# A change to a kernel

A Trainium2 kernel in Tile for eight cores. Each change is traced through the code before it is run; then its result is given, and at the end why.

## The inputs

From the reference program:

~~~python
kernel_name = 'mk_sandwich_d1_jaxref_r8_d1d55c'
~~~

The reference program's inputs, by name, type and shape, before any split over the cores:

~~~text
L0_attn_x: bfloat16 [4, 1024, 128]
L0_attn_W_dq: bfloat16 [128, 32]
L0_attn_W_uq: bfloat16 [32, 128]
L0_attn_W_dkv: bfloat16 [128, 32]
L0_attn_W_uk: bfloat16 [32, 128]
L0_attn_W_uv: bfloat16 [32, 128]
L0_attn_W_o: bfloat16 [128, 128]
L0_ffn_wqkv: bfloat16 [2, 128, 1536]
L0_ffn_q_scale: bfloat16 [2, 64]
L0_ffn_k_scale: bfloat16 [2, 64]
L0_ffn_wo: bfloat16 [2, 512, 128]
L0_ffn_ln_g: bfloat16 [2, 128]
L0_ffn_ln_b: bfloat16 [2, 128]
L0_ffn_w1: bfloat16 [2, 128, 682]
L0_ffn_b1: bfloat16 [2, 682]
L0_ffn_w2: bfloat16 [2, 341, 128]
L0_ffn_b2: bfloat16 [2, 128]
~~~

## The kernel

This version passes the check below.

~~~python
import ml_dtypes
import numpy as np
import concourse.bass as bass
from concourse import mybir
BF = mybir.dt.bfloat16
F32 = mybir.dt.float32
ACT = mybir.ActivationFunctionType
ALU = mybir.AluOpType
S = 1024
T = 580
BASE1 = 448
NEG = -1e30
CHUNKS = [(0, 256), (256, 324)]
def input_shard_spec():
    return {
        "L0_attn_x": (("core_a", "core_b"), None, None),
        "L0_attn_W_uq": (None, "hbm"),
        "L0_attn_W_uk": (None, "hbm"),
        "L0_attn_W_uv": (None, "hbm"),
    }
def _tables():
    D = 64
    half_idx = np.arange(0, D, 2, dtype=np.float64)
    inv = 1.0 / 10000.0 ** (half_idx / D)
    base = (half_idx + 0.4 * D) / (1.4 * D)
    out = np.zeros((2, 4, 128, T), np.float64)
    for h in range(2):
        t = np.arange(T) + h * BASE1
        f = inv[:, None] * t[None, :]
        power = (t - 512) / 32.0
        sc = base[:, None] ** power[None, :]
        c, s = np.cos(f), np.sin(f)
        cq = np.concatenate([c * sc, c * sc], 0)
        sq = np.concatenate([-s * sc, s * sc], 0)
        ck = np.concatenate([c / sc, c / sc], 0)
        sk = np.concatenate([-s / sc, s / sc], 0)
        for i, a in enumerate((cq, sq, ck, sk)):
            out[h, i] = np.concatenate([a, a], 0)
    return out.astype(ml_dtypes.bfloat16)
def _consts():
    ident = np.eye(128)
    r = np.arange(64)[:, None]
    q = np.arange(64)[None, :]
    cur = np.where(q >= r, 0.0, NEG)
    prev = np.where(r >= q, 0.0, NEG)
    none = np.full((64, 64), NEG)
    ev, od, ev0 = np.concatenate([cur, prev]), np.concatenate([prev, cur]), np.concatenate([cur, none])
    rep = lambda m: np.tile(m[:, None, :], (1, 4, 1)).reshape(128, 256)
    mask = np.concatenate([rep(ev), rep(od)], 1)
    mask0 = np.concatenate([rep(ev0), rep(od)], 1)
    k = np.arange(128)[:, None]
    tri = np.where(k <= np.arange(128)[None, :], 1.0, 0.0)
    selg = np.zeros((128, 256))
    selg[:64, 14] = 1
    selg[64:, 15] = 1
    etop = np.zeros((128, 128))
    etop[:64, :64] = np.eye(64)
    ebot = ident - etop
    onesp = np.zeros((128, 4, 32))
    for a in range(4):
        onesp[:, a, 8 * a:8 * a + 8] = 1
    c = np.concatenate([ident, tri, onesp.reshape(128, 128), np.zeros((128, 128)), etop, ebot, np.ones((128, 128)), mask, mask0, selg], 1)
    selb = np.zeros((128, 8, 128))
    for t in range(8):
        selb[2 * t, t, :64] = 1
        selb[2 * t + 1, t, 64:] = 1
    return c.astype(ml_dtypes.bfloat16), selb.reshape(128, 1024).astype(ml_dtypes.bfloat16)
def kernel(tc, ins, outs):
    nc = tc.nc
    out = outs[0]
    g = {k.replace("L0_attn_", "a_").replace("L0_ffn_", "f_"): v for k, v in ins.items()}
    PE, DVE, AC, PL, SP = nc.tensor, nc.vector, nc.scalar, nc.gpsimd, nc.sync
    mm = PE.matmul
    pid = nc.partition_id()
    half = pid % 2
    tab_np = _tables()
    cst_np, selb_np = _consts()
    tab_d = nc.inline_tensor(tab_np, name="ropetab")
    cst_d = nc.inline_tensor(cst_np, name="cst")
    selb_d = nc.inline_tensor(selb_np, name="selbt")
    x = g["a_x"]
    BLK = [(b * 128, min(128, T - b * 128)) for b in range(5)]
    import contextlib
    st = contextlib.ExitStack()
    with st:
        cp = st.enter_context(tc.sbuf_pool(name="const", bufs=1))
        wk = st.enter_context(tc.sbuf_pool(name="work", bufs=3))
        sm = st.enter_context(tc.sbuf_pool(name="small", bufs=4))
        def ct(shape, name, dt=BF):
            return cp.tile(shape, dt, name=name)
        st1 = contextlib.ExitStack()
        p1 = st1.enter_context(tc.sbuf_pool(name="attn", bufs=1))
        def ct1(shape, name, dt=BF):
            return p1.tile(shape, dt, name=name)
        xall = ct1([128, 8, 128], "xall")
        SP.dma_start(out=xall[:, 0:4, :], in_=x[0, 0:512, :].rearrange("(b p) c -> p b c", p=128))
        wd = ct1([128, 64], "wd")
        AC.dma_start(out=wd[:, 0:32], in_=g["a_W_dq"][:, :])
        AC.dma_start(out=wd[:, 32:64], in_=g["a_W_dkv"][:, :])
        cst = ct([128, cst_np.shape[1]], "cst")
        SP.dma_start(out=cst[:, 0:512], in_=cst_d[:, 0:512])
        wu = ct1([64, 64], "wu")
        AC.dma_start(out=wu[0:32, :], in_=g["a_W_uq"][:, :])
        AC.dma_start(out=wu[32:64, :], in_=g["a_W_uk"][:, :])
        wuv = ct1([64, 64], "wuv")
        AC.dma_start(out=wuv[32:64, :], in_=g["a_W_uv"][:, :])
        SP.dma_start(out=xall[:, 4:8, :], in_=x[0, 512:1024, :].rearrange("(b p) c -> p b c", p=128))
        cs_ = lambda i: cst[:, 128 * i:128 * i + 128]
        ident, tri, zer, etop, ebot, ones = cs_(0), cs_(1), cs_(3), cs_(4), cs_(5), cs_(6)
        onesp = cs_(2).rearrange("p (t c) -> p t c", c=32)
        tri2 = tri.unsqueeze(1).to_broadcast([128, 2, 128])
        maskA, mask0, selg = cst[:, 896:1408], cst[:, 1408:1920], cst[:, 1920:2176]
        eps = ct([128, 1], "eps", F32)
        DVE.memset(eps[:], 1e-5)
        zf = ct([128, 512], "zf")
        DVE.memset(zf[:], 0)
        wup = ct1([64, 2, 128], "wup")
        DVE.memset(wup[:], 0)
        VP = ct1([128, 8, 8, 32], "VP")
        PL.memset(VP[:, 0:4], 0)
        PL.memset(VP[:, 4:8], 0)
        for p0 in (0, 32):
            w_ = wu[p0:p0 + 32, :].rearrange("p (a j d) -> p a j d", a=2, d=8)
            A_ = wup[p0:p0 + 32, 0, :].rearrange("p (j s) -> p j s", s=32)
            B_ = wup[p0:p0 + 32, 1, :].rearrange("p (j s) -> p j s", s=32)
            DVE.tensor_copy(out=A_[:, :, 0:8], in_=w_[:, 0, :, :])
            DVE.tensor_copy(out=B_[:, 2:4, 0:8], in_=w_[:, 1, 0:2, :])
            DVE.tensor_copy(out=B_[:, 0:2, 0:8], in_=w_[:, 1, 2:4, :])
        def rstd_of(mv, n, m=128):
            r = sm.tile([128, 8], F32, name="rstd")
            AC.activation(out=r[0:m, 0:n], in_=mv[0:m, 0:n, 1], func=ACT.Ln, bias=eps[0:m, :])
            AC.activation(out=r[0:m, 0:n], in_=r[0:m, 0:n], func=ACT.Exp, scale=-0.5)
            return r
        def stats(src, mv, i, m):
            bs = sm.tile([128, 6], F32, name="bnst")
            DVE.bn_stats(out=bs[0:m, :], in_=src)
            DVE.bn_aggr(out=mv[0:m, i, :], in_=bs[0:m, :])
        def lnorm_block(src, m, dst, mv, r, i):
            DVE.tensor_scalar(out=dst, in0=src, scalar1=mv[0:m, i, 0:1], scalar2=r[0:m, i:i + 1], op0=ALU.subtract, op1=ALU.mult)
        AC.preload_act_table_set("natural_log_exp_and_others")
        SL = 1028
        QT = ct1([128, 2, S], "QT")
        KT = ct1([128, 2, S], "KT")
        every = ct([64, 8, SL], "every")
        OT = ct([64, SL], "OT")
        xnT = ct1([128, S], "xnT")
        cT = ct1([64, S], "cT")
        DVE.memset(OT[:, S:SL], 0)
        def load_rest():
            L = {}
            L["xown"] = xown = ct([128, 5, 128], "xown")
            SP.dma_start(out=xown[:, 0:4, :], in_=x[0, bass.ds(half * BASE1, 512), :].rearrange("(b p) c -> p b c", p=128))
            SP.dma_start(out=xown[0:64, 4, :], in_=x[0, bass.ds(half * BASE1 + 512, 64), :])
            SP.dma_start(out=xown[64:68, 4, :], in_=x[0, 576:580, :])
            L["woa"] = woa = ct([64, 2, 128], "woa")
            SP.dma_start(out=woa[:], in_=g["a_W_o"][:, :].rearrange("(r p) c -> p r c", p=64))
            SP.dma_start(out=cst[:, 512:2176], in_=cst_d[:, 512:2176])
            L["selb"] = ct([128, 1024], "selb")
            SP.dma_start(out=L["selb"][:], in_=selb_d[:, :])
            qk4 = ct([4, 64], "qk4")
            SP.dma_start(out=qk4[0:2, :], in_=g["f_q_scale"][:, :])
            SP.dma_start(out=qk4[2:4, :], in_=g["f_k_scale"][:, :])
            vec6 = ct([6, 128], "vec6")
            SP.dma_start(out=vec6[0:2, :], in_=g["f_ln_g"][:, :])
            SP.dma_start(out=vec6[2:4, :], in_=g["f_ln_b"][:, :])
            SP.dma_start(out=vec6[4:6, :], in_=g["f_b2"][:, :])
            b1r = ct([2, 682], "b1r")
            SP.dma_start(out=b1r[:], in_=g["f_b1"][:, :])
            tabs = ct([128, 4, T], "tabs")
            SP.dma_start(out=tabs[:], in_=tab_d[bass.ds(half, 1), :, :, :].rearrange("o k p t -> p (o k) t"))
            for nm, shp in (("wq", [128, 1536]), ("wsw", [128, 16, 2, 32]), ("wo", [128, 4, 128]), ("w1", [128, 682]), ("w2", [114, 3, 128])):
                L[nm] = [ct(shp, f"{nm}{l}") for l in range(2)]
            for l in range(2):
                SP.dma_start(out=L["wq"][l][:], in_=g["f_wqkv"][l, :, :])
                wv_ = L["wq"][l][:, 0:1024].rearrange("p (h two d) -> p h two d", two=2, d=32)
                PL.tensor_copy(out=L["wsw"][l][:, :, 0, :], in_=wv_[:, :, 1, :])
                PL.tensor_copy(out=L["wsw"][l][:, :, 1, :], in_=wv_[:, :, 0, :])
                SP.dma_start(out=L["wo"][l][:], in_=g["f_wo"][l, :, :].rearrange("(c p) n -> p c n", p=128))
                SP.dma_start(out=L["w1"][l][:], in_=g["f_w1"][l, :, :])
                SP.dma_start(out=L["w2"][l][0:114, 0:2, :], in_=g["f_w2"][l, 0:228, :].rearrange("(c p) n -> p c n", p=114))
                SP.dma_start(out=L["w2"][l][0:113, 2, :], in_=g["f_w2"][l, 228:341, :])
                SP.dma_start(out=L["w2"][l][113:114, 2, :], in_=g["f_b2"][l:l + 1, :])
            svd = ct([4, 2, 2, 64], "svd")
            for r in range(2):
                DVE.tensor_copy(out=svd[:, 0, r, :], in_=qk4[:])
                DVE.tensor_copy(out=svd[:, 1, r, 0:32], in_=qk4[:, 32:64])
                DVE.tensor_copy(out=svd[:, 1, r, 32:64], in_=qk4[:, 0:32])
            vp = pgt([128, 64])
            mm(vp[:, 0:4], lhsT=svd[:, 0, :, :].rearrange("p r d -> p (r d)"), rhs=ident[0:4, 0:4], start=True, stop=True)
            mm(vp[:, 4:8], lhsT=svd[:, 1, :, :].rearrange("p r d -> p (r d)"), rhs=ident[0:4, 0:4], start=True, stop=True)
            mm(vp[:, 8:14], lhsT=vec6[:], rhs=ident[0:6, 0:6], start=True, stop=True)
            i = 14
            for h2 in range(2):
                for (o_, n_) in HC:
                    mm(vp[0:n_, i:i + 2], lhsT=b1r[:, 341 * h2 + o_:341 * h2 + o_ + n_], rhs=ident[0:2, 0:2], start=True, stop=True)
                    i += 2
            vt_ = ct([128, 32], "vecT", F32)
            DVE.tensor_copy(out=vt_[:, 0:14], in_=vp[:, 0:14])
            DVE.tensor_copy(out=vt_[0:113, 14:26], in_=vp[0:113, 14:26])
            DVE.tensor_copy(out=vt_[96:114, 14:18], in_=vp[96:114, 14:18])
            DVE.tensor_copy(out=vt_[96:114, 20:24], in_=vp[96:114, 20:24])
            L["col"] = lambda i: vt_[:, i:i + 1]
            L["tabl"] = [ct([128, 4, T], "tabl0"), tabs]
            for l in range(2):
                for i, c_ in enumerate((l, 4 + l, 2 + l, 6 + l)):
                    DVE.tensor_scalar(out=L["tabl"][l][:, i, :], in0=tabs[:, i, :], scalar1=vt_[:, c_:c_ + 1], scalar2=None, op0=ALU.mult)
            return L
        HC = [(0, 114), (114, 114), (228, 113)]
        cc_ctx = []
        with tc.psum_pool(name="ps1", bufs=1) as ps1:
            def spt(shape=[128, 2, 512], dt=F32):
                return ps1.tile(shape, dt, name="sp", bufs=3)
            def pgt(shape=[128, 512], dt=F32):
                return ps1.tile(shape, dt, name="pg", bufs=1)
            def stats4(hb):
                mv = sm.tile([128, 4, 2], F32, name="mv1")
                for b in range(4):
                    stats(xall[:, 4 * hb + b, :], mv, b, 128)
                return mv, rstd_of(mv, 4)
            def norm4(hb, mv, r):
                xn = p1.tile([128, 4, 128], BF, name="xn", bufs=2)
                for b in range(4):
                    lnorm_block(xall[:, 4 * hb + b, :], 128, xn[:, b, :], mv, r, b)
                return xn
            def vcopy(hb, vp_):
                for a in range(2):
                    for j in range(4):
                        DVE.tensor_copy(out=VP[:, 4 * hb:4 * hb + 4, 4 * a + j, 8 * j:8 * j + 8], in_=vp_[:, :, 32 * a + 8 * j:32 * a + 8 * j + 8])
            def vmm(hb, vp_):
                for b in range(4):
                    mm(vp_[:, b, :], lhsT=cT[32:64, 512 * hb + 128 * b:512 * hb + 128 * b + 128], rhs=wuv[32:64, :], start=True, stop=True)
            def side1():
                cs = slice(512, 1024)
                mv, r = stats4(1)
                yield
                xn = norm4(1, mv, r)
                yield
                tp = pgt([128, 512], BF)
                for b in range(4):
                    PE.transpose(tp[:, 128 * b:128 * b + 128], xn[:, b, :], ident)
                DVE.tensor_copy(out=xnT[:, cs], in_=tp[:])
                yield
                cps = pgt([64, 512])
                mm(cps[:], lhsT=wd[:], rhs=xnT[:, cs], start=True, stop=True)
                DVE.tensor_copy(out=cT[:, cs], in_=cps[:])
                yield
                for ab in range(2):
                    for p0, dst in ((0, QT), (32, KT)):
                        pp = pgt()
                        mm(pp[:], lhsT=wup[p0:p0 + 32, ab, :], rhs=cT[p0:p0 + 32, cs], start=True, stop=True)
                        DVE.tensor_copy(out=dst[:, ab, cs], in_=pp[:])
                        yield
                vp_ = pgt([128, 4, 64])
                vmm(1, vp_)
                vcopy(1, vp_)
                yield
            def attn1(qc, od, side):
                units = []
                nkb = 4 * (qc + 1)
                for kb in range(nkb):
                    q0 = max(0, 128 * kb - 512 * qc)
                    n = 512 - q0
                    if n > 256:
                        for j in range(4):
                            units.append((kb, [(0, 0, 0, j), (1, 0, 1, j)], n, q0))
                    else:
                        for r in (0, 2):
                            units.append((kb, [(0, 0, 0, r), (1, 0, 0, r + 1), (0, 1, 1, (r + 2) % 4), (1, 1, 1, (r + 3) % 4)], n, q0))
                sps, pts = {}, {}
                def do_s(i):
                    kb, hs, n, q0 = units[i]
                    sp = spt()
                    if True:
                        for bk, jj, ab, j in hs:
                            rt = (j + 2 * ab) % 4
                            rr = slice(32 * rt, 32 * rt + 32)
                            mm(sp[:, bk, jj * n:jj * n + n], lhsT=KT[rr, ab, 128 * kb:128 * kb + 128], rhs=QT[rr, ab, 512 * qc + q0:512 * qc + 512], start=True, stop=True, tile_position=(32 * rt, 0))
                    nj = len(hs) // 2
                    nn = n * nj
                    pt = p1.tile([128, 2, 512], BF, name="pt", bufs=4)
                    AC.activation(out=pt[:, :, 0:nn], in_=sp[:, :, 0:nn], func=ACT.Exp, scale=float(1.0 / np.sqrt(8.0)))
                    if kb >= 4 * qc:
                        for jj in range(nj):
                            v = pt[:, :, jj * n:jj * n + 128]
                            DVE.tensor_tensor(out=v, in0=v, in1=tri2, op=ALU.mult)
                    pts[i] = pt
                def do_pv(i):
                    kb, hs, n, q0 = units[i]
                    pt = pts.pop(i)
                    seen = set()
                    for bk, jj, ab, j in hs:
                        fl = dict(start=(i == 0), stop=(i == len(units) - 1 and (len(hs) == 2 or bk == 1)))
                        rhs = pt[:, bk, jj * n:jj * n + n]
                        mm(od[32 * ab:32 * ab + 32, q0:512], lhsT=VP[:, kb, 4 * ab + j, :], rhs=rhs, tile_position=(0, 32 * ab), **fl)
                        mm(od[64 + 32 * ab:96 + 32 * ab, q0:512], lhsT=onesp[:, j, :], rhs=rhs, tile_position=(0, 64 + 32 * ab), **fl)
                    if i < len(units) - 1:
                        mm(od[0:32, 384:512], lhsT=zf[:, 0:32], rhs=zf[:, 0:128], start=False, stop=False, skip_group_check=True, tile_position=(0, 0))
                N = len(units)
                for i in range(min(3, N)):
                    do_s(i)
                for i in range(N):
                    do_pv(i)
                    if i + 3 < N:
                        do_s(i + 3)
                    if side is not None:
                        next(side, None)
            def norm_out(qc, od):
                ld = p1.tile([64, 512], F32, name="ld", bufs=2)
                AC.activation(out=ld[:], in_=od[64:128, :], func=ACT.Ln)
                AC.activation(out=ld[:], in_=ld[:], func=ACT.Exp, scale=-1.0)
                DVE.tensor_tensor(out=OT[:, 512 * qc:512 * qc + 512], in0=od[0:64, :], in1=ld[:], op=ALU.mult)
            with tc.manual_schedule(engines={mybir.EngineType.PE}):
                wf = ps1.tile([128, 512], F32, name="od", bufs=1)
                def fill(k, n=512):
                    for _ in range(k):
                        mm(wf[:, 0:n], lhsT=zf[:, 0:128], rhs=zf[:, 0:n], start=True, stop=True)
                mv, r = stats4(0)
                xn = norm4(0, mv, r)
                tp = spt([128, 512], BF)
                cs = slice(0, 512)
                fill(13)
                for b in range(4):
                    PE.transpose(tp[:, 128 * b:128 * b + 128], xn[:, b, :], ident)
                    fill(1, 256)
                DVE.tensor_copy(out=xnT[:, cs], in_=tp[:])
                fill(2)
                cps = spt([64, 512])
                mm(cps[:], lhsT=wd[:], rhs=xnT[:, cs], start=True, stop=True)
                DVE.tensor_copy(out=cT[:, cs], in_=cps[:])
                fill(3)
                for ab in range(2):
                    for p0, dst in ((0, QT), (32, KT)):
                        pp = spt([128, 512])
                        mm(pp[:], lhsT=wup[p0:p0 + 32, ab, :], rhs=cT[p0:p0 + 32, cs], start=True, stop=True)
                        e = DVE.tensor_copy if p0 == 0 else AC.copy
                        e(out=dst[:, ab, cs], in_=pp[:])
                    fill(2)
                vp_ = pgt([128, 4, 64])
                vmm(0, vp_)
                vcopy(0, vp_)
                fill(2)
                od0 = ps1.tile([128, 512], F32, name="od", bufs=1)
                attn1(0, od0, side1())
                norm_out(0, od0)
                L = load_rest()
                od1 = pgt()
                attn1(1, od1, None)
                norm_out(1, od1)
        with tc.collective(replica_groups=[list(range(8))], shared_outs=[every[:]], sems=2) as cc:
            i0 = cc.remote_dma_broadcast_einops(every[:, :, 0:512], OT[:, 0:512], remote_sem=cc.sems[0], repeat="R p f -> S p R f")
            i1 = cc.remote_dma_broadcast_einops(every[:, :, 512:SL], OT[:, 512:SL], remote_sem=cc.sems[1], repeat="R p f -> S p R f")
            cc.wait_inc(cc.sems[0], i0, acquire=[every[:, :, 0:512]])
            cc.wait_inc(cc.sems[1], i1, acquire=[every[:, :, 512:SL]])
        st1.close()
        p2 = st.enter_context(tc.sbuf_pool(name="layers", bufs=1))
        def ct2(shape, name, dt=BF):
            return p2.tile(shape, dt, name=name)
        xown, woa, selb, b2r, col = L["xown"], L["woa"], L["selb"], None, L["col"]
        wq, wsw, wo, w1, w2, tabl = (L[k] for k in ("wq", "wsw", "wo", "w1", "w2", "tabl"))
        lng = lambda l: col(8 + l)
        lnb = lambda l: col(10 + l)
        b2c = lambda l: col(12 + l)
        b1 = lambda l, i, n: col(14 + 2 * i + l)[0:n, :]
        ps = st.enter_context(tc.psum_pool(name="ps2", bufs=1))
        def pst(shape, dt=F32, name="mm", bufs=5):
            return ps.tile(shape, dt, name=name, bufs=bufs)
        XS = [ct2([128, 64 + T + 2], f"XS{l}") for l in range(2)]
        kT = [ct2([128, 4, 64 + T], f"kT{l}") for l in range(2)]
        qT = [ct2([128, 4, T], f"qT{l}") for l in range(2)]
        VO = [ct2([128, 5, 512], f"VO{l}") for l in range(2)]
        VE = [ct2([128, 6, 512], f"VE{l}") for l in range(2)]
        OTn = [ct2([128, 4, 1 + T], f"OTn{l}") for l in range(2)]
        hT2 = [ct2([128, T], f"hT2{l}") for l in range(2)]
        uT = [ct2([114, 3, T], f"uT{l}") for l in range(2)]
        z1 = ct2([128, 5, 128], "z1", F32)
        for l in range(2):
            PL.memset(XS[l][:, 0:65], 0)
            PL.memset(XS[l][:, 64 + T:66 + T], 0)
            PL.memset(kT[l][:, :, 0:64], 0)
            PL.memset(OTn[l][:, :, 0:1], 0)
            PL.memset(VE[l][64:128, 0, :], 0)
            PL.memset(uT[l][96:114, 2, :], 1.0)
        pp_ = PE.partition_id()
        ebase = (pp_ // 2) * (2 * SL) + (pp_ % 2) * BASE1
        evf = every[:].rearrange("p r f -> p (r f)")
        x1 = ct2([128, 5, 128], "x1", F32)
        def cblks(c):
            u0, n = CHUNKS[c]
            return [(b, ub, m) for b, (ub, m) in enumerate(BLK) if u0 <= ub < u0 + n]
        xa = pst([128, 512], name="ss", bufs=1)
        xb = pst([128, 2, 512], name="sp", bufs=1)
        ys = [xa[:, 0:128], xa[:, 128:256], xb[:, 0, 0:128], xb[:, 0, 128:256], xb[:, 1, 0:128]]
        mvas = [sm.tile([128, 3, 2], F32, name="mvc") for _ in range(2)]
        mvbs = [sm.tile([128, 3, 2], F32, name="mvd") for _ in range(2)]
        for mv in mvas + mvbs:
            DVE.memset(mv[:], 1.0)
        for b, (ub, m) in enumerate(BLK):
            for r in range(2):
                mm(ys[b][0:m, :], lhsT=evf[:, bass.ds(ebase + r * SL + ub, m)], rhs=woa[:, r, :], start=(r == 0), stop=(r == 1))
        def stage_x(c):
            u0, n = CHUNKS[c]
            blks = cblks(c)
            k = len(blks)
            mva, mvb = mvas[c], mvbs[c]
            for i, (b, ub, m) in enumerate(blks):
                stats(ys[b][0:m, :], mva, i, m)
            ra = rstd_of(mva, k)
            yield
            for i, (b, ub, m) in enumerate(blks):
                DVE.scalar_tensor_tensor(out=z1[0:m, b, :], in0=ys[b][0:m, :], scalar=ra[0:m, i:i + 1], in1=xown[0:m, b, :], op0=ALU.mult, op1=ALU.add)
                stats(z1[0:m, b, :], mvb, i, m)
            rb = rstd_of(mvb, k)
            yield
            tp = pst([128, 512], BF)
            for i, (b, ub, m) in enumerate(blks):
                hn = wk.tile([128, 128], BF, name="hn")
                lnorm_block(z1[0:m, b, :], m, hn[0:m, :], mvb, rb, i)
                PE.transpose(tp[:, 128 * i:128 * i + m], hn[0:m, :], ident[0:m, 0:m])
            e = DVE.tensor_copy if c == 0 else AC.copy
            e(out=XS[0][0:64, 64 + u0:64 + u0 + n], in_=tp[0:64, 0:n])
            e(out=XS[0][64:128, 65 + u0:65 + u0 + n], in_=tp[64:128, 0:n])
            mr = sm.tile([128, 3], F32, name="mr", bufs=2)
            PL.tensor_tensor(out=mr[:, 0:k], in0=mva[:, 0:k, 0], in1=ra[:, 0:k], op=ALU.mult)
            for i, (b, ub, m) in enumerate(blks):
                PL.tensor_scalar(out=x1[0:m, b, :], in0=z1[0:m, b, :], scalar1=mr[0:m, i:i + 1], scalar2=None, op0=ALU.subtract)
            yield
        s0, s1 = stage_x(0), stage_x(1)
        for _ in range(3):
            next(s0)
            next(s1)
        for i in range(60):
            if i % 20 == 0:
                wf = pst([128, 512])
            mm(wf[:, 0:128], lhsT=zf[:, 0:128], rhs=zf[:, 0:128], start=True, stop=True)
        res = ct2([128, 5, 128], "res")
        PL.memset(res[:, 4, :], 0)
        def stage_a(l, c):
            u0, n = CHUNKS[c]
            X = XS[l]
            hx = X[:, 64 + u0:64 + u0 + n]
            ss = pst([128, 512], name="ss", bufs=1)
            sums = []
            for t in range(8):
                A = pst([128, 512])
                mm(A[:, 0:n], lhsT=wq[l][:, 128 * t:128 * t + 128], rhs=hx, start=True, stop=True)
                B = pst([128, 512])
                mm(B[:, 0:n], lhsT=wsw[l][:, 2 * t:2 * t + 2, :, :].rearrange("p a b c -> p (a b c)"), rhs=hx, start=True, stop=True)
                sq = wk.tile([128, 324], BF, name="sq")
                ab_ = wk.tile([128, 324], BF, name="ab")
                AC.copy(out=ab_[:, 0:n], in_=A[:, 0:n])
                AC.activation(out=sq[:, 0:n], in_=A[:, 0:n], func=ACT.Square)
                mm(ss[:, 0:n], lhsT=selg[:, 14 - 2 * t:142 - 2 * t], rhs=sq[:, 0:n], start=(t == 0), stop=(t == 7))
                i = 0 if t < 4 else 2
                a_ = wk.tile([128, 324], BF, name="ra")
                b_ = wk.tile([128, 324], BF, name="rb")
                DVE.tensor_tensor(out=a_[:, 0:n], in0=ab_[:, 0:n], in1=tabl[l][:, i, u0:u0 + n], op=ALU.mult)
                DVE.tensor_tensor(out=b_[:, 0:n], in0=B[:, 0:n], in1=tabl[l][:, i + 1, u0:u0 + n], op=ALU.mult)
                s_ = wk.tile([128, 324], BF, name="rs", bufs=12)
                PL.tensor_tensor(out=s_[:, 0:n], in0=a_[:, 0:n], in1=b_[:, 0:n], op=ALU.add)
                sums.append(s_)
            rc = wk.tile([128, 324], F32, name="rc")
            DVE.tensor_scalar_max(rc[:, 0:n], ss[:, 0:n], 1e-24)
            rl = wk.tile([128, 324], F32, name="rl")
            AC.activation(out=rl[:, 0:n], in_=rc[:, 0:n], func=ACT.Ln)
            rn = wk.tile([128, 324], BF, name="rn")
            AC.activation(out=rn[:, 0:n], in_=rl[:, 0:n], func=ACT.Exp, scale=-0.5)
            for t in (4, 0, 5, 1, 6, 2, 7, 3):
                R = pst([128, 512])
                mm(R[:, 0:n], lhsT=selb[:, 128 * t:128 * t + 128], rhs=rn[:, 0:n], start=True, stop=True)
                dst = qT[l][:, t, u0:u0 + n] if t < 4 else kT[l][:, t - 4, 64 + u0:64 + u0 + n]
                DVE.tensor_tensor(out=dst, in0=R[:, 0:n], in1=sums[t][:, 0:n], op=ALU.mult)
        def stage_v(l, c):
            X = XS[l]
            for b, ub, m in cblks(c):
                vps = pst([128, 512])
                mm(vps[0:m, :], lhsT=X[:, 64 + ub:64 + ub + m], rhs=wq[l][:, 1024:1536], start=True, stop=True)
                AC.copy(out=VO[l][0:m, b, :], in_=vps[0:m, :])
                PL.tensor_copy(out=VE[l][0:64, b, :], in_=VO[l][0:64, b, :])
                if m == 128:
                    PL.tensor_copy(out=VE[l][64:128, b + 1, :], in_=VO[l][64:128, b, :])
        def stage_b(l, c):
            groups = []
            for b, ub, m in cblks(c):
                ws = [(2 * b, 64, 128)]
                nq = min(64, T - 64 * (2 * b + 1))
                ws.append((2 * b + 1, nq, 64 + nq))
                groups.append((b, ws))
            pend = None
            def fin(b, ws, pt):
                ncol = sum(4 * nq for _, nq, _ in ws)
                ot = pst([128, 512])
                dn = pst([128, 512])
                for par in range(2):
                    c0 = 0
                    for wi, (w, nq, nk) in enumerate(ws):
                        mm(dn[64 * par:64 * par + 64, c0:c0 + 4 * nq], lhsT=ones[0:nk, 0:64], rhs=pt[0:nk, par, c0:c0 + 4 * nq], start=True, stop=True)
                        c0 += 4 * nq
                for par in range(2):
                    c0 = 0
                    for wi, (w, nq, nk) in enumerate(ws):
                        V_ = VE[l] if wi == 0 else VO[l]
                        for hp in range(4):
                            h = 2 * hp + par
                            mm(ot[64 * par:64 * par + 64, c0:c0 + nq], lhsT=V_[0:nk, b, 64 * h:64 * h + 64], rhs=pt[0:nk, par, c0:c0 + nq], start=True, stop=True)
                            c0 += nq
                ld = wk.tile([128, 512], F32, name="lld")
                AC.activation(out=ld[:, 0:ncol], in_=dn[:, 0:ncol], func=ACT.Ln)
                AC.activation(out=ld[:, 0:ncol], in_=ld[:, 0:ncol], func=ACT.Exp, scale=-1.0)
                c0 = 0
                for wi, (w, nq, nk) in enumerate(ws):
                    DVE.tensor_tensor(out=OTn[l][:, :, 1 + 64 * w:1 + 64 * w + nq], in0=ot[:, c0:c0 + 4 * nq].rearrange("p (h q) -> p h q", q=nq), in1=ld[:, c0:c0 + 4 * nq].rearrange("p (h q) -> p h q", q=nq), op=ALU.mult)
                    c0 += 4 * nq
            for b, ws in groups:
                ncol = sum(4 * nq for _, nq, _ in ws)
                sp = pst([128, 2, 512], name="sp", bufs=1)
                mk = mask0 if b == 0 else maskA
                for par in range(2):
                    c0 = 0
                    for wi, (w, nq, nk) in enumerate(ws):
                        mrhs = mk[:, 256 * wi:256 * wi + 256].rearrange("p (h q) -> p h q", q=64)[:, :, 0:nq]
                        mm(sp[:, par, c0:c0 + 4 * nq].rearrange("p (h q) -> p h q", q=nq), lhsT=ident, rhs=mrhs, start=(wi == 0), stop=False, skip_group_check=True)
                        c0 += 4 * nq
                for wi, (w, nq, nk) in enumerate(ws):
                    for hp in range(4):
                        c0 = 256 * wi + hp * nq
                        for par in range(2):
                            pr = slice(64 * par, 64 * par + 64)
                            last = wi == len(ws) - 1 and hp == 3
                            qx = qT[l][pr, hp, 64 * w:64 * w + nq]
                            if wi == 1:
                                mm(sp[0:nk, par, c0:c0 + nq], lhsT=kT[l][pr, hp, 64 * w:64 * w + nk], rhs=qx, start=False, stop=last, skip_group_check=True)
                            else:
                                for hf in range(2):
                                    kk = 64 * (w + 1 - hf)
                                    mm(sp[64 * hf:64 * hf + 64, par, c0:c0 + nq], lhsT=kT[l][pr, hp, kk:kk + 64], rhs=qx, start=False, stop=last, skip_group_check=True, tile_position=(64 * par, 64 * hf))
                pt = wk.tile([128, 2, 512], BF, name="lpt")
                AC.activation(out=pt[:, :, 0:ncol], in_=sp[:, :, 0:ncol], func=ACT.Exp, scale=8.0)
                if pend:
                    fin(*pend)
                pend = (b, ws, pt)
            fin(*pend)
        def ln_chunk(srcs, mvname="mvc"):
            mv = sm.tile([128, 3, 2], F32, name=mvname)
            DVE.memset(mv[:], 1.0)
            for i, (s_, m) in enumerate(srcs):
                stats(s_, mv, i, m)
            return mv, rstd_of(mv, len(srcs))
        def stage_c(l, c):
            X = XS[l]
            u0, n = CHUNKS[c]
            blks = cblks(c)
            Hs = [pst([128, 128]) for _ in blks]
            for i, (b, ub, m) in enumerate(blks):
                for hf in range(2):
                    cs = slice(64 * hf, 64 * hf + 64)
                    for hp in range(4):
                        mm(Hs[i][0:m, cs], lhsT=OTn[l][:, hp, 1 + ub - hf:1 + ub - hf + m], rhs=wo[l][:, hp, cs], start=(hp == 0), stop=False)
                    mm(Hs[i][0:m, cs], lhsT=X[:, 64 + ub:64 + ub + m], rhs=ident[:, cs], start=False, stop=True)
            mv, r = ln_chunk([(Hs[i][0:m, :], m) for i, (b, ub, m) in enumerate(blks)])
            tp = pst([128, 512], BF)
            for i, (b, ub, m) in enumerate(blks):
                hn = wk.tile([128, 128], BF, name="hn")
                lnorm_block(Hs[i][0:m, :], m, hn[0:m, :], mv, r, i)
                PE.transpose(tp[:, 128 * i:128 * i + m], hn[0:m, :], ident[0:m, 0:m])
            DVE.tensor_scalar(out=hT2[l][:, u0:u0 + n], in0=tp[:, 0:n], scalar1=lng(l), scalar2=lnb(l), op0=ALU.mult, op1=ALU.add)
        def stage_d(l, c):
            u0, n = CHUNKS[c]
            for c_, (o_, n_) in enumerate(HC):
                G = pst([128, 512])
                mm(G[0:n_, 0:n], lhsT=w1[l][:, 341 + o_:341 + o_ + n_], rhs=hT2[l][:, u0:u0 + n], start=True, stop=True)
                gl = wk.tile([114, 324], BF, name="gl")
                AC.activation(out=gl[0:n_, 0:n], in_=G[0:n_, 0:n], func=ACT.Gelu, bias=b1(l, 3 + c_, n_))
                Ap = pst([128, 512])
                mm(Ap[0:n_, 0:n], lhsT=w1[l][:, o_:o_ + n_], rhs=hT2[l][:, u0:u0 + n], start=True, stop=True)
                DVE.scalar_tensor_tensor(out=uT[l][0:n_, c_, u0:u0 + n], in0=Ap[0:n_, 0:n], scalar=b1(l, c_, n_), in1=gl[0:n_, 0:n], op0=ALU.add, op1=ALU.mult)
            AC.preload_act_table_set("natural_log_exp_and_others")
        def stage_e(l, c):
            X = XS[l]
            u0, n = CHUNKS[c]
            if l == 0:
                xo = pst([128, 512])
                for hp in range(4):
                    mm(xo[:, 0:n], lhsT=wo[l][:, hp, :], rhs=OTn[l][:, hp, 1 + u0:1 + u0 + n], start=(hp == 0), stop=False)
                mm(xo[:, 0:n], lhsT=etop, rhs=X[:, 64 + u0:64 + u0 + n], start=False, stop=False)
                mm(xo[:, 0:n], lhsT=ebot, rhs=X[:, 65 + u0:65 + u0 + n], start=False, stop=False)
                for c_, (o_, n_) in enumerate(HC):
                    mm(xo[:, 0:n], lhsT=w2[l][0:114, c_, :], rhs=uT[l][0:114, c_, u0:u0 + n], start=False, stop=(c_ == 2))
                DVE.tensor_copy(out=XS[1][0:64, 64 + u0:64 + u0 + n], in_=xo[0:64, 0:n])
                DVE.tensor_copy(out=XS[1][64:128, 65 + u0:65 + u0 + n], in_=xo[64:128, 0:n])
            else:
                blks = cblks(c)
                Ys = [pst([128, 128]) for _ in blks]
                for i, (b, ub, m) in enumerate(blks):
                    for hp in range(4):
                        mm(Ys[i][0:m, :], lhsT=OTn[l][:, hp, 1 + ub:1 + ub + m], rhs=wo[l][:, hp, :], start=(hp == 0), stop=False)
                    mm(Ys[i][0:m, :], lhsT=X[:, 64 + ub:64 + ub + m], rhs=etop, start=False, stop=False)
                    mm(Ys[i][0:m, :], lhsT=X[:, 65 + ub:65 + ub + m], rhs=ebot, start=False, stop=False)
                    for c_, (o_, n_) in enumerate(HC):
                        mm(Ys[i][0:m, :], lhsT=uT[l][0:114, c_, ub:ub + m], rhs=w2[l][0:114, c_, :], start=False, stop=(c_ == 2))
                mv, r = ln_chunk([(Ys[i][0:m, :], m) for i, (b, ub, m) in enumerate(blks)])
                for i, (b, ub, m) in enumerate(blks):
                    t = wk.tile([128, 128], F32, name="t1")
                    lnorm_block(Ys[i][0:m, :], m, t[0:m, :], mv, r, i)
                    DVE.tensor_tensor(out=res[0:m, b, :], in0=t[0:m, :], in1=x1[0:m, b, :], op=ALU.add)
        allr = [ct2([128, 8, 256], "allr0"), ct2([128, 8, 384], "allr1")]
        engs = [SP, AC]
        def gather(c):
            A_ = allr[c]
            nb = 2 + c
            with tc.collective(replica_groups=[list(range(8))], shared_outs=[A_[:]], sems=1) as cc:
                (recv,) = cc.sems
                inc = cc.remote_dma_broadcast_einops(A_[:], res[:, 2 * c:2 * c + nb, :].rearrange("p b c -> p (b c)"), remote_sem=recv, repeat="R p f -> S p R f")
                cc.wait_inc(recv, inc, acquire=[A_[:]])
            V = A_[:].rearrange("p (t h) (b c) -> p h t b c", h=2, c=128)
            def st_(e, h, b0, k, p0, m, t0):
                for i in range(k):
                    o = out[:, t0 + i * m:t0 + i * m + m, :].rearrange("t p c -> p t c")
                    e.dma_start(out=o, in_=V[p0:p0 + m, h, :, b0 + i, :])
            if c == 0:
                st_(SP, 0, 0, 2, 0, 128, 0)
                st_(SP, 1, 1, 1, 4, 124, 580)
            else:
                st_(SP, 0, 0, 2, 0, 128, 256)
                st_(AC, 1, 0, 2, 0, 128, 704)
                st_(SP, 0, 2, 1, 0, 68, 512)
                st_(AC, 1, 2, 1, 0, 64, 960)
        with tc.manual_schedule(engines={mybir.EngineType.Activation}):
            stage_a(0, 0)
            stage_v(0, 0)
            stage_b(0, 0)
            stage_a(0, 1)
            stage_c(0, 0)
            stage_d(0, 0)
            stage_e(0, 0)
            stage_v(0, 1)
            stage_b(0, 1)
            stage_a(1, 0)
            stage_v(1, 0)
            stage_c(0, 1)
            stage_d(0, 1)
            stage_e(0, 1)
            stage_b(1, 0)
            stage_a(1, 1)
            stage_c(1, 0)
            stage_d(1, 0)
            stage_e(1, 0)
            gather(0)
            stage_v(1, 1)
            stage_b(1, 1)
            stage_c(1, 1)
            stage_d(1, 1)
            stage_e(1, 1)
        gather(1)
~~~

## The check

Each version is built for the chip and then run in the instruction-level simulator with its race detector on. The run must end, and the outputs must be finite and agree with the reference within bounds. A version can fail by a data race, a semaphore race, a deadlock, NaN or inf, wrong values, a read of memory that it has not written, or a refusal by the build. The simulator fills memory that was never written with NaN and refuses most reads of bytes that still belong to an earlier tile. Tile gives a tile its slot at its first write; tiles of one tag take their slots in the order in which the code first writes them, while other ready work may be reordered; a deadlock over slots is found when the kernel is built. The race detector takes semaphore waits and drains, with what follows from them, as order. Queue order serves between TensorE's matmuls and transposes, except in the row-tile case below; on another engine it does not order a compute instruction's write after an earlier compute instruction's read, whatever the distance. It also counts as data races, when nothing orders them, two engines on one PSUM bank and 32-partition quadrant, reads included; two matmuls from different row tiles of one tiling mode into one bank and quadrant; and two Pool instructions in which different Q7 cores both read or both write the same 16 partitions, the cores being counted from each operand's start partition. A wait on an engine's compute instruction covers its earlier compute instructions. Most reads of SBUF or PSUM bytes last written under another tensor's name are refused, padding included.

## Change 1, to the kernel above

~~~diff
--- before.py
+++ after.py
@@ -294,10 +294,13 @@
                         mm(od[32 * ab:32 * ab + 32, q0:512], lhsT=VP[:, kb, 4 * ab + j, :], rhs=rhs, tile_position=(0, 32 * ab), **fl)
                         mm(od[64 + 32 * ab:96 + 32 * ab, q0:512], lhsT=onesp[:, j, :], rhs=rhs, tile_position=(0, 64 + 32 * ab), **fl)
                     if i < len(units) - 1:
-                        mm(od[0:32, 384:512], lhsT=zf[:, 0:32], rhs=zf[:, 0:128], start=False, stop=False, skip_group_check=True, tile_position=(0, 0))
+                        nf = 256 if qc == 0 else 128
+                        mm(od[0:32, 512 - nf:512], lhsT=zf[:, 0:32], rhs=zf[:, 0:nf], start=False, stop=False, skip_group_check=True, tile_position=(0, 0))
                 N = len(units)
                 for i in range(min(3, N)):
                     do_s(i)
+                for i in range(5 if qc == 0 else 3):
+                    mm(od[:, :], lhsT=zf[:, 0:128], rhs=zf[:], start=True, stop=True, skip_group_check=True)
                 for i in range(N):
                     do_pv(i)
                     if i + 3 < N:
@@ -362,7 +365,7 @@
         b2c = lambda l: col(12 + l)
         b1 = lambda l, i, n: col(14 + 2 * i + l)[0:n, :]
         ps = st.enter_context(tc.psum_pool(name="ps2", bufs=1))
-        def pst(shape, dt=F32, name="mm", bufs=5):
+        def pst(shape, dt=F32, name="mb", bufs=2):
             return ps.tile(shape, dt, name=name, bufs=bufs)
         XS = [ct2([128, 64 + T + 2], f"XS{l}") for l in range(2)]
         kT = [ct2([128, 4, 64 + T], f"kT{l}") for l in range(2)]
@@ -397,6 +400,8 @@
         for b, (ub, m) in enumerate(BLK):
             for r in range(2):
                 mm(ys[b][0:m, :], lhsT=evf[:, bass.ds(ebase + r * SL + ub, m)], rhs=woa[:, r, :], start=(r == 0), stop=(r == 1))
+        for i in range(22):
+            mm(xb[:, 1, 256:384], lhsT=zf[:, 0:128], rhs=zf[:, 0:128], start=True, stop=True)
         def stage_x(c):
             u0, n = CHUNKS[c]
             blks = cblks(c)
@@ -428,10 +433,6 @@
         for _ in range(3):
             next(s0)
             next(s1)
-        for i in range(60):
-            if i % 20 == 0:
-                wf = pst([128, 512])
-            mm(wf[:, 0:128], lhsT=zf[:, 0:128], rhs=zf[:, 0:128], start=True, stop=True)
         res = ct2([128, 5, 128], "res")
         PL.memset(res[:, 4, :], 0)
         def stage_a(l, c):
@@ -441,14 +442,17 @@
             ss = pst([128, 512], name="ss", bufs=1)
             sums = []
             for t in range(8):
-                A = pst([128, 512])
+                A = pst([128, 512], name="ma", bufs=3)
                 mm(A[:, 0:n], lhsT=wq[l][:, 128 * t:128 * t + 128], rhs=hx, start=True, stop=True)
-                B = pst([128, 512])
+                B = pst([128, 512], name="ma", bufs=3)
                 mm(B[:, 0:n], lhsT=wsw[l][:, 2 * t:2 * t + 2, :, :].rearrange("p a b c -> p (a b c)"), rhs=hx, start=True, stop=True)
                 sq = wk.tile([128, 324], BF, name="sq")
                 ab_ = wk.tile([128, 324], BF, name="ab")
                 AC.copy(out=ab_[:, 0:n], in_=A[:, 0:n])
-                AC.activation(out=sq[:, 0:n], in_=A[:, 0:n], func=ACT.Square)
+                if t % 2:
+                    AC.activation(out=sq[:, 0:n], in_=A[:, 0:n], func=ACT.Square)
+                else:
+                    PL.tensor_tensor(out=sq[:, 0:n], in0=ab_[:, 0:n], in1=ab_[:, 0:n], op=ALU.mult)
                 mm(ss[:, 0:n], lhsT=selg[:, 14 - 2 * t:142 - 2 * t], rhs=sq[:, 0:n], start=(t == 0), stop=(t == 7))
                 i = 0 if t < 4 else 2
                 a_ = wk.tile([128, 324], BF, name="ra")
@@ -458,14 +462,16 @@
                 s_ = wk.tile([128, 324], BF, name="rs", bufs=12)
                 PL.tensor_tensor(out=s_[:, 0:n], in0=a_[:, 0:n], in1=b_[:, 0:n], op=ALU.add)
                 sums.append(s_)
+                yield
             rc = wk.tile([128, 324], F32, name="rc")
             DVE.tensor_scalar_max(rc[:, 0:n], ss[:, 0:n], 1e-24)
             rl = wk.tile([128, 324], F32, name="rl")
             AC.activation(out=rl[:, 0:n], in_=rc[:, 0:n], func=ACT.Ln)
             rn = wk.tile([128, 324], BF, name="rn")
             AC.activation(out=rn[:, 0:n], in_=rl[:, 0:n], func=ACT.Exp, scale=-0.5)
+            yield
             for t in (4, 0, 5, 1, 6, 2, 7, 3):
-                R = pst([128, 512])
+                R = pst([128, 512], name="ma", bufs=3)
                 mm(R[:, 0:n], lhsT=selb[:, 128 * t:128 * t + 128], rhs=rn[:, 0:n], start=True, stop=True)
                 dst = qT[l][:, t, u0:u0 + n] if t < 4 else kT[l][:, t - 4, 64 + u0:64 + u0 + n]
                 DVE.tensor_tensor(out=dst, in0=R[:, 0:n], in1=sums[t][:, 0:n], op=ALU.mult)
@@ -478,6 +484,7 @@
                 PL.tensor_copy(out=VE[l][0:64, b, :], in_=VO[l][0:64, b, :])
                 if m == 128:
                     PL.tensor_copy(out=VE[l][64:128, b + 1, :], in_=VO[l][64:128, b, :])
+                yield
         def stage_b(l, c):
             groups = []
             for b, ub, m in cblks(c):
@@ -535,8 +542,10 @@
                                     mm(sp[64 * hf:64 * hf + 64, par, c0:c0 + nq], lhsT=kT[l][pr, hp, kk:kk + 64], rhs=qx, start=False, stop=last, skip_group_check=True, tile_position=(64 * par, 64 * hf))
                 pt = wk.tile([128, 2, 512], BF, name="lpt")
                 AC.activation(out=pt[:, :, 0:ncol], in_=sp[:, :, 0:ncol], func=ACT.Exp, scale=8.0)
+                yield
                 if pend:
                     fin(*pend)
+                    yield
                 pend = (b, ws, pt)
             fin(*pend)
         def ln_chunk(srcs, mvname="mvc"):
@@ -624,30 +633,29 @@
                 st_(AC, 1, 0, 2, 0, 128, 704)
                 st_(SP, 0, 2, 1, 0, 68, 512)
                 st_(AC, 1, 2, 1, 0, 64, 960)
+        def cde(l, c):
+            stage_c(l, c)
+            yield
+            stage_d(l, c)
+            yield
+            stage_e(l, c)
+            yield
+        def merge(*gs):
+            gs = list(gs)
+            while gs:
+                for g_ in list(gs):
+                    if next(g_, "end") == "end":
+                        gs.remove(g_)
+        def chain(*gs):
+            for g_ in gs:
+                yield from g_
         with tc.manual_schedule(engines={mybir.EngineType.Activation}):
-            stage_a(0, 0)
-            stage_v(0, 0)
-            stage_b(0, 0)
-            stage_a(0, 1)
-            stage_c(0, 0)
-            stage_d(0, 0)
-            stage_e(0, 0)
-            stage_v(0, 1)
-            stage_b(0, 1)
-            stage_a(1, 0)
-            stage_v(1, 0)
-            stage_c(0, 1)
-            stage_d(0, 1)
-            stage_e(0, 1)
-            stage_b(1, 0)
-            stage_a(1, 1)
-            stage_c(1, 0)
-            stage_d(1, 0)
-            stage_e(1, 0)
+            merge(stage_a(0, 0), stage_v(0, 0))
+            merge(stage_b(0, 0), chain(stage_a(0, 1), stage_v(0, 1)))
+            merge(chain(cde(0, 0)), stage_b(0, 1))
+            merge(stage_a(1, 0), chain(stage_v(1, 0), cde(0, 1)))
+            merge(stage_b(1, 0), chain(stage_a(1, 1), stage_v(1, 1)))
+            merge(cde(1, 0), stage_b(1, 1))
             gather(0)
-            stage_v(1, 1)
-            stage_b(1, 1)
-            stage_c(1, 1)
-            stage_d(1, 1)
-            stage_e(1, 1)
+            merge(cde(1, 1))
         gather(1)
~~~

### Trace

1. Hunks in order.
- `do_pv`: the zero filler into `od[0:32, ...]` becomes 256 wide for `qc == 0` and stays 128 wide for `qc == 1`.
- `attn1`: 5 or 3 zero matmuls over all of `od` are added before the first `do_pv`.
- `pst`: the default tag goes from "mm" with 5 slots to "mb" with 2.
- After `ys`: 22 zero matmuls into `xb[:, 1, 256:384]`. The 60 fillers on `pst` tiles are removed.
- `stage_a`: A, B and R use tag "ma" with 3 slots. For even t the square moves to Pool. Yields are added.
- `stage_v`, `stage_b`: yields.
- `cde`, `merge`, `chain`: new host-side functions. The stage calls are re-ordered.

2. Filler in `do_pv`. Could the wider range touch elements whose bits are unset? Unit 0 has kb=0, q0=0, n=512, so its two heads write od rows 0:32 and 32:64 over columns 0:512 with start, and the `onesp` matmuls do the same for 64:96 and 96:128. Columns 256:512 of quadrant 0 hold set bits after that, and the filler adds `zf` times `zf`, which is zero. `zf` is [128, 512] and memset by `DVE.memset(zf[:], 0)`. Harmless.

3. Zero matmuls over `od`. They use start=True and write zeros. The following `do_pv(0)` starts again in each quadrant and overwrites. All of these are TensorE writes with 128 contraction rows, so no different row tiles meet in the bank: the `do_pv` matmuls sit at row position 0. For `qc == 0`, `od0` takes the single "od" slot after `wf`, whose last writes come earlier on PE. For `qc == 1`, `od1 = pgt()` takes the "pg" slot after `vp` has been copied out. No cycle there, since `vp`'s readers do not depend on `od1`.

4. The 22 matmuls into `xb`. Bank 1 of `xb` also holds `ys[4]` at columns 0:128. A start clears the bits of the whole bank, not its data, and `ys[4]` has finished both r=0 and r=1 by then. DVE later reads `ys[4]` from that bank, and Tile serializes two engines on one bank within a tensor, as it sees the same tile. Nothing reads columns 256:384. Closed.

5. PSUM total in `ps2`: "mb" 2 banks, "ma" 3, "ss" 1, "sp" 2 for [128, 2, 512] fp32. That is 8 banks, and the Trainium skill's PSUM page gives 8 per partition. It fits exactly.

6. Pool square: `PL.tensor_tensor(out=sq[:, 0:n], in0=ab_[:, 0:n], in1=ab_[:, 0:n], op=ALU.mult)`. All operands are SBUF bf16, so the ban on Pool reaching PSUM is not met. `ab_` is written by `AC.copy` on columns 0:n first. All operands start at partition 0, so each core keeps its own 16 partitions. The result is the square of a bf16-rounded value, a small rounding change.

7. Merge order and data. `stage_b(0, 0)` needs VO/VE blocks 0 and 1 and qT/kT chunk 0: the first merge finishes both. `stage_b(0, 1)` runs after `stage_a(0, 1)` and `stage_v(0, 1)`. `stage_a(1, 0)` reads XS[1] columns 64:320, written by `stage_e(0, 0)` in the merge before, with column 64 of the bottom half from the memset. `stage_a(1, 1)` comes after `stage_e(0, 1)`. No merge holds two `stage_a` or two `stage_b`, so "ss" and "sp" with one slot each have one user at a time. `sums` keeps 8 of 12 "rs" slots.

8. "ma" with three slots: per t, A and B are allocated and released by AC copy/Square and by the DVE multiply. R is released by its DVE multiply. None waits for a later "ma" tile.

9. "mb" with two slots, users one by one. `stage_x`: one `tp` per chunk, copied out. `stage_v`: one `vps`, copied out by AC. `stage_b.fin`: `dn` is written first, then `ot`; two slots hold both, and neither needs a third. `stage_d`: G then Ap; G is released by Gelu and Ap by the DVE multiply. `stage_e` for l=0: one `xo`.

10. `stage_c`: `Hs = [pst([128, 128]) for _ in blks]`. How many live at once? BLK is (0,128), (128,128), (256,128), (384,128), (512,68). CHUNKS[0] = (0, 256) gives blocks 0 and 1. CHUNKS[1] = (256, 324) covers 256 up to 580 and gives blocks 2, 3 and 4: three tiles.
For c=0: Hs[0] and Hs[1] fill both slots; stats read both, `rstd_of` follows, `lnorm_block` reads Hs[0], and that frees its slot. The first write of `tp` is the transpose of `hn` 0, which follows that read. So `tp` gets its slot. Closed for c=0.

11. For c=1, in the fourth merge, `cde(0, 1)` runs `stage_c(0, 1)`. Hs[0] takes one slot at its first matmul, Hs[1] the other. Hs[2]'s first matmul needs a third "mb" slot, so it must wait until Hs[0] or Hs[1] is released. Hs[0]'s last reader is `lnorm_block(Hs[0][0:m, :], m, hn[0:m, :], mv, r, i)`, which reads `r`.
`r` comes from `rstd_of(mv, len(srcs))` with n=3, whose Ln reads `mv[0:m, 0:n, 1]`, including entry 2. Entry 2 is written by `stats` of Hs[2]. So Hs[2] waits for the release of Hs[0], which waits for r, which waits for the stats of Hs[2].

12. Could anything break the cycle? A [128, 128] fp32 tile still takes one padded bank, so two tiles do not share a slot. The three matmul groups are on one tag, and no line in the diff gives Hs another tag or more slots. The Ln depends on the memset of `mv`, but also on all three aggregates in program order, so it cannot go early. Reordering other ready work frees neither slot. Under the former "mm" with 5 slots three Hs plus `tp` fitted.

13. Same shape later: `Ys = [pst([128, 128]) for _ in blks]` in `stage_e(1, 1)` has three tiles normalized by a common `ln_chunk`, so it would stop in the same way.

14. Weighing. Everything else traced closes: the zero fills, the bank count, the Pool square and the stage order. The "mb" cycle is certain on every schedule, because it follows from data dependence and slot count alone. A slot cycle is found when the kernel is built, before any simulated race or value could be seen. The forecast is a deadlock over "mb" slots in `stage_c(0, 1)`.

Verdict before the run: it deadlocks (chance of passing: 3 in 100).

### Result

The version deadlocked.

~~~text
concourse.bass_interp.DeadlockException: Deadlock detected!
Tile mvc_2655 (needed by I-2656, InstMemset from kernel.py::553) is waiting for a slot of tag 'mvc' (without tag= or offset=, a tile's tag is its name) of pool 'small' (bufs=4); all of that tag's slots are held by mvc_1819, mvc_2286, mvc_2409, mvc_2578.
Tile sp_2030 (needed by I-2031, InstMatmult from kernel.py::528) is waiting for a slot of tag 'sp' (without tag= or offset=, a tile's tag is its name) of pool 'ps2' (bufs=1); all of that tag's slots are held by sp_1983.
Tile mb_1788 (needed by I-1809, InstMatmult from kernel.py::566) is waiting for a slot of tag 'mb' (without tag= or offset=, a tile's tag is its name) of pool 'ps2' (bufs=2); all of that tag's slots are held by mb_1786, mb_1787.
Tile ma_1910 (needed by I-1911, InstMatmult from kernel.py::448) is waiting for a slot of tag 'ma' (without tag= or offset=, a tile's tag is its name) of pool 'ps2' (bufs=3); all of that tag's slots are held by ma_1844, ma_1881, ma_1908.
If the tiles on a line above must be live at the same time, raise bufs= for their tag or give some of them another tag.
Core 0, ins I-1810, InstMatmult from kernel.py::566 deadlocked waiting for instruction I-1809, InstMatmult from kernel.py::566 to start in instruction I-1810
Core 0, ins I-1811, InstMatmult from kernel.py::566 deadlocked waiting for instruction I-1810, InstMatmult from kernel.py::566 to start in instruction I-1811
Core 0, ins I-1813, InstMatmult from kernel.py::567 deadlocked waiting for instruction I-1812, InstMatmult from kernel.py::566 to start in instruction I-1813
Core 0, ins I-1814, InstMatmult from kernel.py::566 deadlocked waiting for instruction I-1813, InstMatmult from kernel.py::567 to start in instruction I-1814
Core 0, ins I-1815, InstMatmult from kernel.py::566 deadlocked waiting for instruction I-1813, InstMatmult from kernel.py::567 to start in instruction I-1815
[cut]
~~~

## Trying a fix

Steps 11 and 13 found it: mb_1788, the third H tile, whose first matmul is I-1809 at line 566, needs a slot while mb_1786 and mb_1787 hold both. Give the third H and third Y another bank; "ma" lends one, keeping the total of eight.

~~~diff
--- before.py
+++ after.py
@@ -559,5 +559,5 @@
             u0, n = CHUNKS[c]
             blks = cblks(c)
-            Hs = [pst([128, 128]) for _ in blks]
+            Hs = [pst([128, 128]) if i < 2 else pst([128, 128], name="ma", bufs=3) for i in range(len(blks))]
             for i, (b, ub, m) in enumerate(blks):
                 for hf in range(2):
@@ -599,5 +599,5 @@
             else:
                 blks = cblks(c)
-                Ys = [pst([128, 128]) for _ in blks]
+                Ys = [pst([128, 128]) if i < 2 else pst([128, 128], name="ma", bufs=3) for i in range(len(blks))]
                 for i, (b, ub, m) in enumerate(blks):
                     for hp in range(4):
~~~

All three statistics can now finish with two tiles on "mb" and one on "ma"; tp then follows the last read of Hs[0]. No stage_a keeps A, B or R across a yield, so program order always leaves a "ma" slot, and the waits on mvc, sp and ma should clear. PSUM stays at eight banks. What remains is a race or a value fault in the merged stages that the deadlock hid. Chance of passing: 83 in 100.

The patched version passed the check.

The pass confirms that the build now orders everything and that the deadlock hid no race or wrong value the check finds; the patched version was not run on a chip. The patch cures the fault and keeps the "mb" and "ma" split. It gives up some room for overlap: a "ma" bank is held through the shared statistics. The `Hs` line also serves `stage_c(1, 1)`. No run tested the `Ys` hunk alone.

## Why change 1 failed

By the check's slot rule, a tile waits at its first write until a slot of its tag is free, and reordering frees none while the holders' last reads depend on the waiting tile. `ln_chunk` makes every `lnorm_block` depend on the statistics of all the blocks. Before the change, five "mm" slots covered the three tiles of c=1 plus `tp`.

On a chip. The build stops while the instructions are being ordered, so no program exists and nothing reaches a chip.

The trace in hindsight. The forecast of a deadlock was right, and step 11 decided it. Step 12's doubt, whether reordering could free a slot, is settled by the result. Step 13's place, `Ys` in `stage_e(1, 1)`, has no "mb" line of its own in the printed report; the patched version moves its third tile to "ma" as well. `stage_c(1, 1)`, which the trace did not list, has the same three tiles and is covered by the `Hs` line.

To carry over. When a change cuts the slots of a tag, count for every caller, at its largest chunk, the tiles that must be live together before the first can be released, especially where one shared statistic needs all of them.
